# A change to a kernel

A Trainium2 kernel in raw Bass. Each change is traced through the code before it is run; then its result is given, and at the end why.

## The inputs

From the reference program:

~~~python
kernel_name = 'mk_flamingo_gated_d1_seqx_r8_33a254'
~~~

The reference program's inputs, by name, type and shape:

~~~text
x: float32 [16, 128, 256]
ctx_2048: float32 [16, 128, 256]
g_xattn: float32 [1]
g_ffn: float32 [1]
L0_xattn_ssm_kernel: float32 [16, 256]
L0_xattn_D: float32 [16]
L0_ffn_Wg: float32 [256, 8]
L0_ffn_W1: float32 [8, 256, 352]
L0_ffn_W3: float32 [8, 256, 352]
L0_ffn_W2: float32 [8, 352, 256]
L0_ffn_sw1: float32 [256, 352]
L0_ffn_sw3: float32 [256, 352]
L0_ffn_sw2: float32 [352, 256]
~~~

## The kernel

This version passes the check below. Parts that the changes do not touch are left out, as marked.

~~~python
from contextlib import ExitStack
import concourse.bass as bass
from concourse import mybir
F32 = mybir.dt.float32
F32R = mybir.dt.float32r
I32 = mybir.dt.int32
ALU = mybir.AluOpType
ACT = mybir.ActivationFunctionType
AX_X = mybir.AxisListType.X
P = 128
B, CH, L = 16, 128, 256
DH = 8
H = CH // DH
BLK = L // P
NG = 4
GB = B // NG
PL = BLK * GB
NPL = 36
KVH = NPL * PL
QPL = 12
CW = QPL * PL
E, HID, CAP = 8, 352, B * CH // 8
KPAD = L + P - 1
HC = (0, 128, HID - 128)
AGAIN = 2 * 128 - HC[2]
GUW, DW = 2 * 2 * HID, 3 * L
ROW = L + 2
HP = 3 * 128
SHW = 2 * 2 * HP
EPS = 1e-5
UNITS = H // 2
ROUNDED = (4, 5, 6, 7, 8, 10, 12, 14)
DOWN_SPLITS = [("shared", 4)] + [("expert", blk) for blk in ROUNDED if blk >= 8]
CONV = NG * UNITS
THREE_BANKS = 15
XRING, BRING = 4, 4
OUT_OF_RANGE = 4096.0
SPLIT_HIGH, SPLIT_SLOT = 9, 10
SETS = 5
SGS = 3
ROUTER_SLOT = 6
KVQ = 4 * KVH
KVRING = 5
REST_SLOT = 21
TERMS = 8
TURNS = 22
FULL_TERMS = 2
HEADS = 24
TROW = HEADS * 64
EXPERT_SPLIT_SLOT = CONV + 12
DOWN_SLOTS = {CONV + 5: 4, EXPERT_SPLIT_SLOT + 1: 8}
DOWN_LOW_SLOTS = {CONV + 5: 4, EXPERT_SPLIT_SLOT + 2: 8}
STEPS = {
    "ln1_stats": 1, "ln1_scale": 2, "ln1_apply": 2, "turn_q": 5,
    "turn_r0": 1, "turn_r1": 2, "residual0": 2, "residual1": 3, "ln2_stats": 3, "ln2_scale": 4, "ln2_apply": 5,
    "turn_xT": 6, "tokens_low": 7, "logits": 10, "exp": 10, "places": 12, "gate": 12, "scatter": 12,
}
FIRST_STEPS = {"ln2_stats": 3, "ln2_scale": 3, "ln2_apply": 4, "turn_xT": 7, "tokens_low": 8}
THIRD_STEPS = {"ln2_apply": 4, "logits": 9, "exp": 9, "places": 10, "gate": 10, "scatter": 10}
OWN_STEPS = (FIRST_STEPS, {}, THIRD_STEPS)
LAST_STEPS = {
    "turn_r0": 1, "turn_r1": 1, "residual0": 2, "residual1": 2, "ln2_stats": 2, "ln2_scale": 2, "ln2_apply": 2,
    "turn_xT": 4, "tokens_low": 5, "logits": 7, "exp": 7, "gate": 8, "places": 9, "scatter": 9,
}
SCATTER_REST = {24: 0, CONV: 1}
POOL_SUMS = [("ln1", g) for g in range(1, NG)]
PREPARING = ("ln1_stats", "ln1_scale", "ln1_apply", "turn_q")
def due(step, s):
    if step in PREPARING:
        g, late = divmod(s - STEPS[step], UNITS)
        return g + 1 if late == 0 and 0 < g + 1 < NG else -1
    if s == CONV + LAST_STEPS[step]:
        return NG - 1
    for g, own in enumerate(OWN_STEPS):
        if s == UNITS * (g + 1) + own.get(step, STEPS[step]):
            return g
    return -1
def kv_due(s):
    g, i = divmod(s, UNITS)
    return (g + 1, i // 2) if i % 2 == 0 and g + 1 < NG else (-1, 0)
def unit(s):
    g, i = divmod(s, UNITS)
    return g, (i + 4 * (g % 2)) % UNITS
def z_place(s):
    return s % 3 if s < THREE_BANKS else (s - THREE_BANKS) % 2
def z_before(s):
    return max((k for k in range(s) if z_place(k) == z_place(s)), default=-1)
def quarter(g, i):
    return (i + 2 * (g % 2)) % 4
def first_head(g, u):
    return 2 * u + 8 * (g % 2)
def terms_of(g):
    return TERMS if g < FULL_TERMS else TERMS // 2
def shared_uses():
    first = {8 * g + 16 + i - (g == 2): ("gu", 2 * g + i, 2) for g in range(NG - 1) for i in range(2)}
# ... lines 96 to 110 left out
SHARED_AT = shared_uses()
SLOTS = max(SHARED_AT) + 1
XE_SLOT = SLOTS - 2
def expert_uses():
    uses = []
    for n in range(8, 16):
        uses += [("gu", n, 0), ("gu", n, 1)]
        if n > 8:
            uses += [("y", n - 1, 0)]
        uses += [("gu", n, 2)]
    return uses + [("y", 15, 0)]
FU = [SHARED_AT[s] for s in sorted(SHARED_AT)]
SHARED_USES = len(FU)
WIDE_USES = sum(s < CONV + 2 for s in SHARED_AT)
FU += expert_uses()
FU_AT = {use: n for n, use in enumerate(FU)}
GU_SEQ = [use for use in FU if use[0] == "gu"]
GU_NUM = {use: n for n, use in enumerate(GU_SEQ)}
SPLIT_SEQ = [use for use in GU_SEQ if use[1] in ROUNDED]
SPLIT_NUM = {use: n for n, use in enumerate(SPLIT_SEQ)}
def use_ahead(n):
    k = max((m for m in range(n) if FU[m][0] == "gu"), default=-1)
    return FU[k] if k >= 0 and FU[k] in SPLIT_NUM and all(FU[m][0] != "gu" for m in range(k + 1, n)) and n == k + 1 else None
def down_number(blk):
    return 0 if blk < 8 else DOWN_SPLITS.index(("expert", blk))
def gu_last(blk):
    return max(FU_AT[("gu", blk, c)] for c in range(3))
def transposing_uses():
    uses = [("q", 0, 0), ("q", 0, 1)]
    for s in range(SLOTS):
        for what, step, parts in (("logits", "logits", (0,)), ("r", "turn_r0", (0,)), ("r", "turn_r1", (1,)), ("q", "turn_q", (0, 1)),
                                  ("xT", "turn_xT", (0, 1)), ("pos", "places", (0,))):
            if due(step, s) >= 0:
                uses += [(what, due(step, s), k) for k in parts]
    uses += [("xe", e, 0) for e in range(E)]
    return uses
TP = transposing_uses()
TP_AT = {use: n for n, use in enumerate(TP)}
BY_ACT = {"q": True, "xT": False, "xe": False, "r": False, "logits": False, "pos": False}
def build(nc, x, ctxt, kpad, skip_d, g_x, g_f, wg, w1, w3, w2, sw1, sw3, sw2, out):
    xd = nc.dram_tensor("xd_scratch", (E * CAP, ROW), F32, kind="Internal").ap()
    kskip = nc.dram_tensor("kskip_scratch", (H, KPAD), F32, kind="Internal").ap()
    out_rows = out.rearrange("b c l -> (b c) l")
    with ExitStack() as ctx:
        def sb(name, shape, dt=F32):
            return ctx.enter_context(nc.sbuf_tensor(name, shape, dt))
        def sem(name):
            return ctx.enter_context(nc.semaphore(name))
        x_sb = sb("x_sb", [P, B, L])
        with ExitStack() as convolving:
            ct = convolving.enter_context(nc.sbuf_tensor("ct", [P, 2, H * CW], F32))
            toep = convolving.enter_context(nc.sbuf_tensor("toep", [P, H, L], F32))
# ... lines 163 to 166 left out
        terms = sb("terms", [P, TERMS * TROW])
# ... lines 168 to 175 left out
        with ExitStack() as early:
            qr = early.enter_context(nc.sbuf_tensor("qr", [P, 2, H * QPL * PL], F32))
# ... lines 178 to 223 left out
        after, o = kv, 0
# ... lines 225 to 236 left out
        z = [ctx.enter_context(nc.psum_tensor(f"z{i}", [P, 2, 512], F32)) for i in range(2)]
        fbz = ctx.enter_context(nc.psum_tensor("fbz", [P, 2, 512], F32))
        fb = [fbz[:, i, :] for i in range(2)]
        z_banks = [*z, fbz]
        tp = [ctx.enter_context(nc.psum_tensor(f"tp{i}", [P, 512], F32)) for i in range(2)]
        x_in = [sem(f"x_in{g}") for g in range(NG)]
        ctx_in = [sem(f"ctx_in{g}") for g in range(NG)]
        ctx_first = sem("ctx_first")
# ... lines 245 to 254 left out
        small_in = sem("small_in")
        gates_in = sem("gates_in")
        gates_copied = sem("gates_copied")
        shared_gu_in = sem("shared_gu_in")
        shared_down_in = sem("shared_down_in")
        gu_in = [sem(f"gu_in{i}") for i in range(SETS)]
        down_in = [sem(f"down_in{i}") for i in range(SETS)]
        router_placed = sem("router_placed")
        lg_copied = sem("lg_copied")
        w_high = sem("w_high")
        w_low_dve = sem("w_low_dve")
        w_low_pool = sem("w_low_pool")
        xd_zeroed = sem("xd_zeroed")
        pool_consts = sem("pool_consts")
        dve_consts = sem("dve_consts")
        tanh_done = sem("tanh_done")
        skip_added = sem("skip_added")
        skip_stored = sem("skip_stored")
        kv_pool = sem("kv_pool")
        kv_dve = sem("kv_dve")
        kv_square = sem("kv_square")
        stats_done = sem("stats_done")
        rstd_done = sem("rstd_done")
        xn_done = sem("xn_done")
        xrow_done = sem("xrow_done")
        xrow_dve = sem("xrow_dve")
        q_done = sem("q_done")
        z_ready = sem("z_ready")
        prods = sem("prods")
        folded = sem("folded")
        expert_memory = sem("expert_memory")
        tp_ready = sem("tp_ready")
        tp_free_act = sem("tp_free_act")
        tp_free_dve = sem("tp_free_dve")
        f_ready = sem("f_ready")
        silu_done = sem("silu_done")
        x_high = sem("x_high")
        f_free = sem("f_free")
        hidden_high = sem("hidden_high")
        hidden_low = sem("hidden_low")
# ... lines 295 to 309 left out
        stored = [sem(f"stored{i}") for i in range(2)]
        def view(t, off, dims, parts=P):
            a = t[:]
            row = a.ap[0][0]
            return bass.AP(a.tensor, a.offset + off, [[row, parts], *dims])
        def tp_wait(eng, n):
            if n >= 2:
                by_act = BY_ACT[TP[n - 2][0]]
                count = sum(BY_ACT[TP[k][0]] == by_act for k in range(n - 1))
                eng.wait_ge(tp_free_act if by_act else tp_free_dve, count)
        def f_bank(n):
            if n < WIDE_USES:
                return fb[n % 2][:, :], n - 2
            m = n - WIDE_USES + WIDE_USES % 2
            k = m % 6
            bank = fb[k][:, :] if k < 2 else z[(k - 2) // 2][:, k % 2, :]
            if m < 2:
                return bank, n - 2
            return bank, (n - 6 if m >= 6 else None)
        def last_bank(t):
            return f_bank(len(FU) - 1 + t)[0]
        def plain(ap):
            return ap.bitcast(F32)
        def turned_high(eng, n):
            eng.wait_ge(x_high, sum(use[0] in ("xT", "xe") for use in TP[:n + 1]))
        def rows(blk, c):
            return HID - 256 if blk >= 8 and c == 2 else P
        def hidden(blk, c):
            return hL[:, blk % 4, :] if c == 2 else hT[:, blk % 2, c, :]
        def hidden_free(eng, blk, c):
            before = blk - (4 if c == 2 else 2)
            if before in ROUNDED:
                eng.wait_ge(hidden_low, SPLIT_NUM[("gu", before, c)] + 1)
            elif before >= 0:
                eng.wait_ge(f_ready, FU_AT[("y", before, 0)] + 1)
        def rounded_hidden(blk, c, low):
            return hid_tail[:, blk % 4, low, :] if c == 2 else hid_head[:, blk % 2, c, low, :]
        def rounded_down(blk, low, first=0, n=DW):
            return down_parts[:, down_number(blk) % 2, low, first:first + n]
        def raw_down(blk):
            return shared_down[:, :] if blk < 8 else down_set[(blk - 8) % SETS]
        def halves_ready(eng, blk):
            eng.wait_ge(hidden_low, 1 + max(SPLIT_NUM[("gu", blk, c)] for c in range(3)))
# ... lines 353 to 355 left out
        NORM_AT = {what: n for n, what in enumerate(norms)}
        def norm_read(eng, n):
            what, g = norms[n]
            eng.wait_ge(xn_done if what == "ln1" else xrow_done, g + 1)
            if n == 0:
                eng.wait_ge(xn_dve, 1)
        def load_rows(sp, e):
            if e == 0:
                for i in range(2):
                    sp.wait_ge(scattered[i], 16 * B // 2)
            if e >= XRING:
                sp.wait_ge(tp_ready, TP_AT[("xe", e - XRING, 0)] + 1)
                sp.wait_ge(tok_done, e - XRING + 1)
                sp.wait_ge(f_free, FU_AT[("y", 8 + e - XRING, 0)] + 1)
            sp.dma_start(xe[:, e % XRING, :, :],
                         xd[e * CAP:(e + 1) * CAP, :].rearrange("(t p) n -> p t n", p=P)).then_inc(xe_in[e % XRING], 16)
        def kv_planes(g, i, o, a, dims_kv, dims_ct):
            return (view(kv, (4 * g + i) % KVRING * KVQ + o, [[KVH, 4], *dims_kv]),
                    view(ct, (g % 2) * H * CW + 4 * quarter(g, i) * CW + a, [[CW, 4], *dims_ct]))
        def kv_products(eng, g, i, first, done):
            n = 4 - first
            dst, left = kv_planes(g, i, 64 * first, 0, [[64, n], [1, 64]], [[0, n], [1, 64]])
            _, right = kv_planes(g, i, 0, PL * first, [], [[PL, n], [1, 64]])
            eng.tensor_tensor(dst, left, right, ALU.mult)
            dst, left = kv_planes(g, i, 256, 0, [[1, 32]], [[1, 32]])
            _, right = kv_planes(g, i, 0, 32, [], [[1, 32]])
            eng.tensor_tensor(dst, left, right, ALU.mult).then_inc(done, 1)
        def kv_place_free(eng, g, i):
            eng.wait_ge(ctx_in[g], 16)
            if 4 * g + i >= KVRING:
                eng.wait_ge(z_ready, 2 * (4 * g + i - KVRING) + 2)
# ... lines 387 to 390 left out
            def mul(row, col, zo, qo, td, zd, qd):
                return eng.tensor_tensor(view(terms, t0 + row * TROW + col, [[64, 2], *td]),
                                         view(src, zo, [[512, 2], *zd]),
                                         view(qr, q0 + qo, [[CW, 2], *qd]), ALU.mult)
# ... lines 395 to 402 left out
        def _(sp):
            def load_ctx(g):
                if g >= 2:
                    sp.wait_ge(kv_pool, 4 * (g - 2) + 3)
                    sp.wait_ge(kv_square, 4 * (g - 2) + 3)
                    if g == 2:
                        sp.wait_ge(kv_dve, 1)
                sp.dma_start(ct[:, g % 2, :], ctxt[g]).then_inc(ctx_in[g], 16)
            def load_x(g):
                if g == 0:
                    for i, done in ((0, x_half), (2, x_in[0])):
                        sp.dma_start(x_sb[:, i:i + 2, :], x[i:i + 2].rearrange("b c l -> c b l")).then_inc(done, 16)
                    return
                sp.dma_start(x_sb[:, GB * g:GB * (g + 1), :],
                             x[GB * g:GB * (g + 1)].rearrange("b c l -> c b l")).then_inc(x_in[g], 16)
            def load_toeplitz(k):
                h, n = (4 * k, 4) if k else (2, 2)
                src = bass.AP(kskip.tensor, kskip.offset + h * KPAD, [[1, P], [KPAD, n], [1, L]])
                sp.dma_start(toep[:, h:h + n, :], src).then_inc(toep_in[k], 16)
            def load_gu(dst, a1, a3, done):
                for m, a in ((0, a1), (1, a3)):
                    sp.dma_start(dst[:, m * 2 * HID:(m + 1) * 2 * HID].rearrange("p (k n) -> p k n", k=2),
                                 a.rearrange("(k p) n -> p k n", p=P)).then_inc(done, 16)
            def load_shared_gu():
                raw = shared_gu[:, :].rearrange("p (m k n) -> p m k n", m=2, k=2)
                for m, a in ((0, sw1), (1, sw3)):
                    w = a.rearrange("(k p) n -> p k n", p=P)
                    sp.dma_start(raw[:, m, :, 0:2 * P], w[:, :, 0:2 * P]).then_inc(shared_gu_in, 16)
                    sp.dma_start(raw[:, m, :, 2 * P + AGAIN:HP], w[:, :, 2 * P:HID]).then_inc(shared_gu_in, 16)
            def load_tail(dst, a2, done, first):
                sp.dma_start(dst[:, 0:2 * L].rearrange("p (k n) -> p k n", k=2),
                             a2[0:256, :].rearrange("(k p) n -> p k n", p=P)).then_inc(done, 16)
                sp.dma_start(dst[first:first + HID - 256, 2 * L:3 * L], a2[256:HID, :]).then_inc(done, 16)
            def load_expert(e):
                if e == 0:
                    sp.wait_ge(tp_ready, TP_AT[("r", NG - 1, 1)] + 1)
                if e >= SETS:
                    sp.wait_ge(w_low_dve, e - SETS + 2)
                    sp.wait_ge(f_ready, FU_AT[("y", 8 + e - SETS, 0)] + 1)
                load_gu(gu_set[e % SETS], w1[e], w3[e], gu_in[e % SETS])
                load_tail(down_set[e % SETS], w2[e], down_in[e % SETS], 0)
# ... lines 444 to 467 left out
            for n in range(8):
                if n == 2:
                    for e in range(SETS):
                        load_expert(e)
                sp.wait_ge(f_free, FU_AT[("y", n, 0)] + 1)
                sp.dma_start(out[2 * n:2 * n + 2].rearrange("b c l -> c b l"),
                             x_sb[:, 2 * n:2 * n + 2, :]).then_inc(base_stored, 16)
# ... lines 475 to 484 left out
        def _(pool):
            linked = [0]
            def chain(ins):
                linked[0] += 1
                ins.then_inc(plink, 1)
                pool.wait_ge(plink, linked[0])
            def scale_and_bias(n):
                pool.wait_ge(stats_done, n + 1)
                if n >= 1:
                    norm_read(pool, n - 1)
                if norms[n] in POOL_SUMS:
                    chain(pool.tensor_scalar(veps[:, :], mv[:, :, 1], EPS, None, ALU.add))
                    pool.tensor_scalar(mneg[:, :], mv[:, :, 0], -1.0, None, ALU.mult)
                chain(pool.tensor_tensor(rstd[:, :], veps[:, :], mhalf[:, :], ALU.pow))
                pool.tensor_tensor(nbias[:, :], mneg[:, :], rstd[:, :], ALU.mult).then_inc(rstd_done, 1)
# ... lines 500 to 503 left out
            pool.affine_select(out=anti[:, :], in_=anti[:, :], compare_op=ALU.not_equal, fill=1.0, base=1 - P,
                               pattern=[[1, P]], channel_multiplier=1).then_inc(pool_consts, 1)
            chain(pool.memset(rstd[:, :], 1.0))
            chain(pool.tensor_tensor(rstd[:, :], rstd[:, :], rstd[:, :], ALU.pow))
            pool.wait_ge(dve_consts, 5)
            scale_and_bias(0)
            kv_place_free(pool, 0, 1)
            for c in range(1, 4):
                kv_products(pool, 0, c, 1, kv_pool)
            scale_and_bias(1)
            pool.affine_select(out=tri[:, :], in_=ones[:, :], compare_op=ALU.is_ge, fill=0.0, base=-1,
                               pattern=[[1, P]], channel_multiplier=-1).then_inc(pool_consts, 1)
            pool.iota(ebase[:, :, :], pattern=[[0, GB], [CAP, E]], base=0, channel_multiplier=0,
                      allow_small_or_imprecise_dtypes=True).then_inc(pool_consts, 1)
            pool.iota(prio[:, :, :], pattern=[[0, GB], [-1, E]], base=E, channel_multiplier=0,
                      allow_small_or_imprecise_dtypes=True).then_inc(pool_consts, 1)
            def fold(s):
                g, u = unit(s)
                pool.wait_ge(prods, s + 1)
                low, high = (view(terms, first_head(g, u) * 64 + i * 4 * TROW, [[TROW, 4], [1, 128]])
                             for i in range(2))
                pool.tensor_tensor(low, low, high, ALU.add).then_inc(folded, 1)
            def scatter(g, parts):
                for b in parts:
                    n = GB * g + b
                    pool.indirect_dma_start(
                        out=xd, out_offset=bass.IndirectOffsetOnAxis(ap=dest[:, n:n + 1], axis=0),
                        in_=xrow[:, g % 2, b, :], in_offset=None, bounds_check=E * CAP - 1,
                        oob_is_err=False).then_inc(scattered[g % 2], 16)
            def split_up():
                pool.wait_ge(w_high, 1)
                up = slice(2 * HP, 4 * HP)
                pool.tensor_tensor(wl_gu[0][:, up], shared_gu[:, up], plain(wh_gu[0][:, up]),
                                   ALU.subtract).then_inc(w_low_pool, 1)
            for s in range(SLOTS):
                g, i = kv_due(s)
                if g >= 0:
                    kv_place_free(pool, g, i)
                    kv_products(pool, g, i, 1, kv_pool)
                if 1 <= s <= CONV and unit(s - 1)[0] >= FULL_TERMS:
                    fold(s - 1)
                for what in ("ln1", "ln2"):
                    if due(what + "_scale", s) >= 0 and (what, due(what + "_scale", s)) != ("ln1", 1):
                        scale_and_bias(NORM_AT[(what, due(what + "_scale", s))])
                if s == SLOTS - 1:
                    pool.wait_ge(z_ready, CONV)
                    pool.memset(bg[:, :, :, :], 0.0).then_inc(pool_consts, 1)
                g = due("scatter", s)
                if s in SCATTER_REST:
# ... lines 553 to 566 left out
            def gather(e):
                pool.wait_ge(tok_done, e + 1)
                if e == 0:
                    pool.wait_ge(base_stored, 16 * 8)
                    pool.wait_ge(pool_consts, 6)
                if e >= BRING:
                    pool.wait_ge(f_free, FU_AT[("y", 8 + e - BRING, 0)] + 1)
                for t in range(2):
                    pool.indirect_dma_start(
                        out=bg[:, e % BRING, t, :], out_offset=None, in_=out_rows,
                        in_offset=bass.IndirectOffsetOnAxis(ap=tok[:, e, t:t + 1], axis=0),
                        bounds_check=B * CH - 1, oob_is_err=False).then_inc(gathered[e % BRING], 16)
            gather(0)
            for e in range(E):
                if e + 1 < E:
                    gather(e + 1)
                for t in range(2):
                    pool.wait_ge(f_free, FU_AT[("y", 8 + e, 0)] + 1 + (t if e == E - 1 else 0))
                    pool.indirect_dma_start(
                        out=out_rows, out_offset=bass.IndirectOffsetOnAxis(ap=tok[:, e, t:t + 1], axis=0),
# ... lines 587 to 589 left out
        def _(act):
            def normalise(n, dst, free):
                what, g = norms[n]
                act.wait_ge(rstd_done, n + 1)
                free()
                for b in range(2 if n in (0, len(norms) - 1) else GB):
                    last = act.activation(dst(b), x_sb[:, GB * g + b, :], ACT.Identity,
                                          bias=nbias[:, b:b + 1], scale=rstd[:, b:b + 1])
                last.then_inc(xn_done if what == "ln1" else xrow_done, 1)
            def norm1(g):
                def free():
                    if g >= 1:
                        act.wait_ge(tp_ready, TP_AT[("q", g - 1, 1)] + 1)
                normalise(NORM_AT[("ln1", g)], lambda b: xn[:, b, :], free)
            def norm2(g):
                def free():
                    if g == 1:
                        act.wait_ge(xd_zeroed, 16 * 4)
                    if g >= 2:
                        act.wait_ge(scattered[g % 2], 16 * GB)
                normalise(NORM_AT[("ln2", g)], lambda b: xrow[:, g % 2, b, 0:L], free)
            def squares(g, i):
                kv_place_free(act, g, i)
                dst, src = kv_planes(g, i, 0, 0, [[1, 64]], [[1, 64]])
                act.activation(dst, src, ACT.Square).then_inc(kv_square, 1)
            def q_copy(g):
                o = (g % 2) * H * QPL * PL
                if g >= 2:
                    act.wait_ge(prods, UNITS * (g - 1))
                for k in range(BLK):
                    n = TP_AT[("q", g, k)]
# ... lines 621 to 625 left out
                act.activation(view(qr, o + DH * PL, [[QPL * PL, H], [1, 4 * PL]]),
                               view(qr, o, [[QPL * PL, H], [1, 4 * PL]]), ACT.Copy).then_inc(q_done, 1)
            def xT_high(g):
                if g >= 2:
                    act.wait_ge(f_ready, gu_last(2 * (g - 2) + 1) + 1)
                for k in range(2):
                    n = TP_AT[("xT", g, k)]
                    act.wait_ge(tp_ready, n + 1)
                    act.activation(xTh[:, g % 2, k, :], tp[n % 2][:, :], ACT.Copy).then_inc(x_high, 1)
            def exponentials(g):
                act.wait_ge(shifted, g + 1)
                if g >= 1:
                    act.wait_ge(gate_done, g)
                act.activation(ex[:, :, :], sh[:, :, :], ACT.Exp).then_inc(exp_done, 1)
            def silu(n):
                kind, blk, c = FU[n]
                if kind != "gu":
                    return
                k = GU_NUM[FU[n]]
                act.wait_ge(f_ready, n + 1)
                if k >= SGS:
                    act.wait_ge(f_free, FU_AT[GU_SEQ[k - SGS]] + 1)
                bank, _ = f_bank(n)
                if blk < 8 and c == 2:
                    if blk >= 2:
                        act.wait_ge(tp_ready, TP_AT[("logits", blk // 2 - 1, 0)] + 1)
                    act.activation(lgT[:, blk % 2 * 256:(blk % 2 + 1) * 256], bank[0:E, 0:256],
                                   ACT.Copy).then_inc(lg_copied, 1)
                n = rows(blk, c)
                act.activation(sg[0:n, k % SGS, :], bank[0:n, 0:256], ACT.Silu).then_inc(silu_done, 1)
            def hidden_to_high(n):
                use = use_ahead(n)
                if use is None:
                    return
                _, blk, c = use
                act.wait_ge(f_free, FU_AT[use] + 1)
                act.wait_ge(z_ready, CONV)
                before = blk - (4 if c == 2 else 2)
                if before in ROUNDED:
                    act.wait_ge(f_ready, FU_AT[("y", before, 0)] + 1)
                k = rows(blk, c)
                act.activation(rounded_hidden(blk, c, 0)[0:k], hidden(blk, c)[0:k], ACT.Copy).then_inc(hidden_high, 1)
            def down_to_high(blk):
                w = down_number(blk)
                act.wait_ge(z_ready, CONV)
                if blk < 8:
                    act.wait_ge(shared_down_in, 32)
                else:
                    act.wait_ge(down_in[(blk - 8) % SETS], 32 * ((blk - 8) // SETS + 1))
                if w >= 2:
                    last = 7 if w == 2 else DOWN_SPLITS[w - 2][1]
                    act.wait_ge(f_ready, FU_AT[("y", last, 0)] + 1)
                act.activation(rounded_down(blk, 0), raw_down(blk), ACT.Copy).then_inc(down_high, 1)
            def xe_high(e):
                n = TP_AT[("xe", e, 0)]
                act.wait_ge(tp_ready, n + 1)
                act.wait_ge(f_ready, gu_last((5, 7)[e] if e < 2 else 8 + e - 2) + 1)
                act.activation(xTh[:, e % 2, :, 0:CAP], tp[n % 2][:, :].rearrange("p (k n) -> p k n", k=2),
                               ACT.Copy).then_inc(x_high, 1)
            def weights_high(w):
# ... lines 686 to 692 left out
                if e == 0:
                    act.wait_ge(prods, CONV)
                else:
                    act.wait_ge(f_ready, gu_last(8 + e - 2) + 1)
                act.activation(wh_gu[w % 2][:, 0:GUW], gu_set[e % SETS], ACT.Copy).then_inc(w_high, 1)
            act.dma_start(kp[:, :], kpad).then_inc(skip_in, 16)
            act.dma_start(dcol[:, :], bass.AP(skip_d.tensor, skip_d.offset, [[1, H], [1, 1]])).then_inc(skip_in, 16)
            act.dma_start(ct[:, 0, 0:4 * CW], ctxt[0, :, 0:4 * CW]).then_inc(ctx_first, 16)
            act.dma_start(gates[:, 0:1], bass.AP(g_x.tensor, g_x.offset, [[0, 1], [1, 1]])).then_inc(gates_in, 16)
            act.dma_start(gates[:, 1:2], bass.AP(g_f.tensor, g_f.offset, [[0, 1], [1, 1]])).then_inc(gates_in, 16)
# ... lines 703 to 755 left out
        def _(dve):
            linked = [0]
            def chain(ins):
                linked[0] += 1
                ins.then_inc(link, 1)
                dve.wait_ge(link, linked[0])
            def norm_stats(n, first=0):
                what, g = norms[n]
                if n >= 1:
                    dve.wait_ge(rstd_done, n)
                for b in range(first, GB):
                    if n == 0 and b % 2 == 0:
                        dve.wait_ge(x_in[0] if b else x_half, 16)
                    ins = dve.bn_stats(stats[:, b, :], x_sb[:, GB * g + b, :])
                chain(ins)
                for b in range(GB):
                    ins = dve.bn_aggr(mv[:, b, :], stats[:, b, :])
                if norms[n] in POOL_SUMS:
                    ins.then_inc(stats_done, 1)
                    return
                chain(ins)
                dve.tensor_scalar(veps[:, :], mv[:, :, 1], EPS, None, ALU.add)
                dve.tensor_scalar(mneg[:, :], mv[:, :, 0], -1.0, None, ALU.mult).then_inc(stats_done, 1)
            def last_norm():
                g = NG - 1
                dve.wait_ge(rstd_done, len(norms))
                dve.wait_ge(scattered[g % 2], 16 * GB)
                for b in range(2, GB):
                    ins = dve.tensor_scalar(xrow[:, g % 2, b, 0:L], x_sb[:, GB * g + b, :], rstd[:, b:b + 1],
                                            nbias[:, b:b + 1], ALU.mult, ALU.add)
                ins.then_inc(xrow_dve, 1)
            def products(s):
                g, i = divmod(s, UNITS)
                dve.wait_ge(z_ready, s + 1)
                dve.wait_ge(q_done, g + 1)
                before = g - 2 if i < 4 else g - 1
                if before >= 0 and i % 4 == 0:
                    dve.wait_ge(tp_ready, TP_AT[("r", before, 1)] + 1)
                multiply(dve, s, z_banks[z_place(s)]).then_inc(prods, 1)
            def first_residual(g, k):
                n = TP_AT[("r", g, k)]
                dve.wait_ge(tp_ready, n + 1)
                if g == 0 and k == 0:
                    dve.wait_ge(tanh_done, 1)
                xb = x_sb[:, GB * g + 2 * k:GB * g + 2 * k + 2, :].rearrange("p b l -> p (b l)")
                ins = dve.scalar_tensor_tensor(out=xb, in0=tp[n % 2][:, :], scalar=tg[:, 0:1], in1=xb,
                                               op0=ALU.mult, op1=ALU.add)
                ins.then_inc(tp_free_dve, 1)
                dve.wait_ge(tp_free_dve, sum(not BY_ACT[k[0]] for k in TP[:n + 1]))
            def bcast(t):
                return view(t, 0, [[1, GB], [0, E]])
# ... lines 807 to 832 left out
            def gate(g):
                dve.wait_ge(exp_done, g + 1)
                chain(dve.tensor_reduce(se[:, :], ex[:, :, :], AX_X, ALU.add))
                chain(dve.reciprocal(gp[:, :], se[:, :]))
                if g == 1:
                    dve.wait_ge(xd_zeroed, 16 * 4)
                if g >= 2:
                    dve.wait_ge(scattered[g % 2], 16 * GB)
                dve.tensor_scalar(xrow[:, g % 2, :, L], gp[:, :], tg[:, 1:2], None,
                                  ALU.mult).then_inc(gate_done, 1)
            def slot_of_token(g):
                n = TP_AT[("pos", g, 0)]
                pos = view(tp[n % 2], 0, [[E, GB], [1, E]])
                dve.wait_ge(tp_ready, n + 1)
                dve.tensor_tensor(t2[:, :, :], pos, oh[:, GB * g:GB * (g + 1), :], ALU.mult).then_inc(tp_free_dve, 1)
                dve.wait_ge(tp_free_dve, sum(not BY_ACT[k[0]] for k in TP[:n + 1]))
                chain(dve.tensor_reduce(slotf[:, :], t2[:, :, :], AX_X, ALU.add))
                dve.tensor_tensor(mine[:, :], mine[:, :], slotf[:, :], ALU.add)
                chain(dve.tensor_scalar(over[:, :], slotf[:, :], float(CAP), OUT_OF_RANGE, ALU.is_ge, ALU.mult))
                dve.scalar_tensor_tensor(out=dest[:, GB * g:GB * (g + 1)], in0=over[:, :], scalar=0.0, in1=mine[:, :],
                                         op0=ALU.add, op1=ALU.add).then_inc(dest_done, 1)
            def feed_forward(n):
                kind, blk, c = FU[n]
                bank, _ = f_bank(n)
                if kind == "gu":
# ... lines 858 to 861 left out
                    dve.tensor_tensor(hidden(blk, c)[0:n, :], bank[0:n, 256:512], sg[0:n, k % SGS, :],
                                      ALU.mult).then_inc(f_free, 1)
                elif blk < 8:
                    dve.wait_ge(f_ready, n + 1)
                    xb = x_sb[:, 2 * blk:2 * blk + 2, :].rearrange("p b l -> p (b l)")
                    dve.scalar_tensor_tensor(out=xb, in0=bank, scalar=tg[:, 1:2], in1=xb,
                                             op0=ALU.mult, op1=ALU.add).then_inc(f_free, 1)
                else:
                    e = blk - 8
                    dve.wait_ge(f_ready, n + 1)
                    dve.wait_ge(gathered[e % BRING], 32 * (e // BRING + 1))
                    if e >= 2:
                        dve.wait_ge(stored[e % 2], 32 * (e // 2))
                    for t in range(2):
                        last = n == len(FU) - 1
                        if last:
                            dve.wait_ge(f_ready, n + 1 + t)
                        ins = dve.scalar_tensor_tensor(
                            out=fin[:, e % 2, t, :], in0=last_bank(t)[:, 0:L] if last else bank[:, t * L:(t + 1) * L],
                            scalar=xe[:, e % XRING, t, L:L + 1], in1=bg[:, e % BRING, t, :],
                            op0=ALU.mult, op1=ALU.add)
                        if last or t == 1:
                            ins.then_inc(f_free, 1)
            def hidden_to_low(n):
                use = use_ahead(n)
                if use is None:
                    return
                _, blk, c = use
                k = SPLIT_NUM[use] + 1
                dve.wait_ge(hidden_high, k)
                n = rows(blk, c)
                dve.tensor_tensor(rounded_hidden(blk, c, 1)[0:n], hidden(blk, c)[0:n],
                                  plain(rounded_hidden(blk, c, 0)[0:n]), ALU.subtract).then_inc(hidden_low, 1)
            def down_to_low(blk):
                dve.wait_ge(down_high, down_number(blk) + 1)
                dve.tensor_tensor(rounded_down(blk, 1), raw_down(blk), plain(rounded_down(blk, 0)),
                                  ALU.subtract).then_inc(down_low, 1)
            def turned_low(g, k):
                n = TP_AT[("xT", g, k)]
                turned_high(dve, n)
                dve.tensor_tensor(xTl[:, g % 2, k, :], tp[n % 2][:, :], plain(xTh[:, g % 2, k, :]),
                                  ALU.subtract).then_inc(tp_free_dve, 1)
            def expert_tokens_low(e):
                n = TP_AT[("xe", e, 0)]
                turned_high(dve, n)
                dve.tensor_tensor(xTl[:, e % 2, :, 0:CAP], tp[n % 2][:, :].rearrange("p (k n) -> p k n", k=2),
                                  plain(xTh[:, e % 2, :, 0:CAP]), ALU.subtract).then_inc(tp_free_dve, 1)
            def weights_low(w):
                dve.wait_ge(w_high, w + 1)
                raw, cols = (shared_gu, slice(0, 2 * HP)) if w == 0 else (gu_set[(w - 1) % SETS], slice(0, GUW))
                dve.tensor_tensor(wl_gu[w % 2][:, cols], raw[:, cols], plain(wh_gu[w % 2][:, cols]),
                                  ALU.subtract).then_inc(w_low_dve, 1)
            def tokens_of_slots(e):
                dve.wait_ge(xe_in[e % XRING], 16 * (e // XRING + 1))
                v = xe[:, e % XRING, :, L + 1]
                chain(dve.tensor_scalar(tv[:, :], v, 0.0, OUT_OF_RANGE, ALU.is_equal, ALU.mult))
                ins = dve.scalar_tensor_tensor(out=tok[:, e, :], in0=tv[:, :], scalar=-1.0, in1=v,
                                               op0=ALU.add, op1=ALU.add)
                ins.then_inc(tok_done, 1)
                dve.wait_ge(tok_done, e + 1)
# ... lines 922 to 924 left out
            dve.memset(acc[:, 0, :], 0.0).then_inc(dve_consts, 1)
            dve.memset(shared_down[0:AGAIN, 2 * L:3 * L], 0.0).then_inc(dve_consts, 1)
            dve.memset(pads, 0.0).then_inc(dve_consts, 1)
            dve.wait_ge(dve_consts, 5)
            dve.wait_ge(skip_in, 32)
            dve.tensor_tensor(kp[:, P - 1:P], kp[:, P - 1:P], dcol[:, :], ALU.add).then_inc(skip_added, 1)
            dve.wait_ge(pool_consts, 1)
            dve.tensor_scalar(d_of[:, :], ident[0:H, 0:2], dcol[:, 0:1], None, ALU.mult).then_inc(d_chosen, 1)
            norm_stats(0)
            dve.wait_ge(ctx_first, 16)
            kv_products(dve, 0, 0, 0, kv_dve)
            dve.wait_ge(rstd_done, 1)
            for b in range(2, GB):
                ins = dve.tensor_scalar(xn[:, b, :], x_sb[:, b, :], rstd[:, b:b + 1], nbias[:, b:b + 1], ALU.mult, ALU.add)
            ins.then_inc(xn_dve, 1)
            dve.wait_ge(anti_turned, 1)
            dve.wait_ge(d_in, 1)
            dve.wait_ge(toep_first, 16)
            for h in range(2):
                dve.scalar_tensor_tensor(out=toep[:, h, 0:P], in0=fb[0][:, 0:P], scalar=d_bc[:, h:h + 1],
                                         in1=toep[:, h, 0:P], op0=ALU.mult, op1=ALU.add).then_inc(diag_added, 1)
            for s in range(SLOTS):
                for k in range(2):
                    if due(f"residual{k}", s) >= 0:
                        first_residual(due(f"residual{k}", s), k)
# ... lines 950 to 1003 left out
        def _(pe):
            def convolve(s):
                g, u = unit(s)
                i = s % UNITS // 2
                if g == 0 and i == 0:
                    pe.wait_ge(kv_dve, 1)
                else:
                    pe.wait_ge(kv_pool, 4 * g + i)
                    pe.wait_ge(kv_square, 4 * g + i)
                if s == 0:
                    pe.wait_ge(diag_added, 2)
                elif g == 0 and (s == 1 or u % 2 == 0):
                    pe.wait_ge(toep_in[u // 2], 16)
                if z_before(s) >= 0:
                    pe.wait_ge(prods, z_before(s) + 1)
                elif z_place(s) == 2:
                    pe.wait_ge(gates_copied, 1)
                zs = z_banks[z_place(s)]
                for k in range(2):
                    h = 2 * u + k
                    o = (4 * g + i) % KVRING * KVQ + h % 4 * KVH
                    pe.matmul(view(zs, k * 512 + GB, [[PL, NPL], [1, GB]]), toep[:, h, P:2 * P],
                              view(kv, o, [[PL, NPL], [1, GB]]), start=True, stop=False,
                              skip_group_check=True)
                    mm = pe.matmul(zs[:, k, 0:KVH], toep[:, h, 0:P], view(kv, o, [[1, KVH]]),
                                   start=False, stop=True, skip_group_check=True)
                mm.then_inc(z_ready, 1)
            def turn_q(g):
                pe.wait_ge(xn_done, g + 1)
                if g == 0:
                    pe.wait_ge(xn_dve, 1)
                for k in range(BLK):
                    n = TP_AT[("q", g, k)]
                    tp_wait(pe, n)
                    for b in range(GB):
                        mm = pe.transpose(tp[n % 2][:, b * P:(b + 1) * P], xn[:, b, k * P:(k + 1) * P], ident[:, :])
                    mm.then_inc(tp_ready, 1)
            def turn_r(g, k):
                pe.wait_ge(prods, UNITS * (g + 1))
                if g >= FULL_TERMS:
                    pe.wait_ge(folded, UNITS * (g + 1 - FULL_TERMS))
                n = TP_AT[("r", g, k)]
                tp_wait(pe, n)
                for j in range(2 * BLK):
                    b, blk = 2 * k + j // BLK, j % BLK
                    for t in range(terms_of(g)):
                        src = view(terms, t * TROW + first_head(g, 0) * 64 + blk * GB + b, [[PL, CH]])
                        mm = pe.matmul(tp[n % 2][:, j * P:(j + 1) * P], src, ident[:, :], is_transpose=True,
                                       start=(t == 0), stop=(t == terms_of(g) - 1))
                mm.then_inc(tp_ready, 1)
            def turn_xT(g):
                pe.wait_ge(xrow_done, g + 1)
                if g == NG - 1:
                    pe.wait_ge(xrow_dve, 1)
                for k in range(2):
                    n = TP_AT[("xT", g, k)]
                    tp_wait(pe, n)
                    for b in range(GB):
                        mm = pe.transpose(tp[n % 2][:, b * P:(b + 1) * P],
                                          xrow[:, g % 2, b, k * P:(k + 1) * P], ident[:, :])
                    mm.then_inc(tp_ready, 1)
            def wait_xT(g):
                pe.wait_ge(tp_free_dve, sum(not BY_ACT[k[0]] for k in TP[:TP_AT[("xT", g, 1)] + 1]))
            def logits(g):
                n = TP_AT[("logits", g, 0)]
                tp_wait(pe, n)
                pe.wait_ge(lg_copied, 2 * (g + 1))
                for b in range(GB):
                    mm = pe.transpose(tp[n % 2][:, b * E:(b + 1) * E], lgT[:, b * P:(b + 1) * P], ident[0:E, 0:E])
                mm.then_inc(tp_ready, 1)
            def places(g):
                n = TP_AT[("pos", g, 0)]
                tp_wait(pe, n)
                pe.wait_ge(onehot, g + 1)
                if g == 0:
                    pe.wait_ge(pool_consts, 3)
                o = tp[n % 2][:, 0:GB * E]
                pe.matmul(o, tri[:, :], oh[:, GB * g:GB * (g + 1), :].rearrange("p b e -> p (b e)"),
                          start=True, stop=False)
                pe.matmul(o, ones[:, :], acc[:, GB * g:GB * (g + 1), :].rearrange("p b e -> p (b e)"),
                          start=False, stop=True).then_inc(tp_ready, 1)
            def feed_forward(n):
                kind, blk, c = FU[n]
                bank, before = f_bank(n)
                if before is None:
                    pe.wait_ge(prods, CONV)
                elif before >= 0:
                    pe.wait_ge(f_free, before + 1)
                else:
                    pe.wait_ge(prods, THREE_BANKS)
                e = blk - 8
                if kind == "gu":
# ... lines 1096 to 1104 left out
                    first = (blk % 2) * 256 if e < 0 else 0
                    for m in range(2):
                        for k in range(2):
                            col = (m * 2 + k) * (HP if e < 0 else HID) + c * P
                            for j, (wt, xt) in enumerate(((wh_gu, xTh), (wl_gu, xTh), (wh_gu, xTl))):
                                mm = pe.matmul(bank[0:rows(blk, c), m * 256:(m + 1) * 256],
                                               wt[w % 2][:, col:col + rows(blk, c)],
                                               xt[:, place, k, first:first + 256],
                                               start=(k == 0 and j == 0), stop=(k == 1 and j == 2))
                    mm.then_inc(f_ready, 1)
                elif n == len(FU) - 1:
                    pe.wait_ge(down_in[e % SETS], 32 * (e // SETS + 1))
                    pe.wait_ge(f_free, f_bank(n + 1)[1] + 1)
                    for t, c in ((0, 0), (0, 1), (1, 0), (0, 2), (1, 1), (1, 2)):
                        pe.wait_ge(f_free, FU_AT[("gu", blk, c)] + 1)
                        mm = pe.matmul(last_bank(t)[:, 0:L], hidden(blk, c)[0:rows(blk, c), t * P:(t + 1) * P],
                                       down_set[e % SETS][0:rows(blk, c), c * L:(c + 1) * L],
                                       start=(c == 0), stop=(c == 2))
                        if c == 2:
                            mm.then_inc(f_ready, 1)
                elif blk in ROUNDED:
                    halves_ready(pe, blk)
                    pe.wait_ge(down_low, down_number(blk) + 1)
                    for t in range(2):
                        for c in range(3):
                            for j, (h_low, d_low) in enumerate(((0, 0), (0, 1), (1, 0))):
                                mm = pe.matmul(bank[:, t * L:(t + 1) * L],
                                               rounded_hidden(blk, c, h_low)[0:rows(blk, c), t * P:(t + 1) * P],
                                               rounded_down(blk, d_low, c * L, L)[0:rows(blk, c), :],
                                               start=(c == 0 and j == 0), stop=(c == 2 and j == 2))
                    mm.then_inc(f_ready, 1)
                else:
                    pe.wait_ge(f_free, gu_last(blk) + 1)
                    if e < 0:
                        pe.wait_ge(shared_down_in, 32)
# ... lines 1140 to 1142 left out
                    for t in range(2):
                        for c in range(3):
                            mm = pe.matmul(bank[:, t * L:(t + 1) * L],
                                           hidden(blk, c)[0:rows(blk, c), t * P:(t + 1) * P],
                                           down[0:rows(blk, c), c * L:(c + 1) * L], start=(c == 0), stop=(c == 2))
                    mm.then_inc(f_ready, 1)
            def turn_xe(e):
                n = TP_AT[("xe", e, 0)]
                tp_wait(pe, n)
                pe.wait_ge(xe_in[e % XRING], 16 * (e // XRING + 1))
                for k in range(2):
                    for t in range(2):
                        mm = pe.transpose(tp[n % 2][:, k * CAP + t * P:k * CAP + (t + 1) * P],
                                          xe[:, e % XRING, t, k * P:(k + 1) * P], ident[:, :])
                mm.then_inc(tp_ready, 1)
            pe.wait_ge(pool_consts, 2)
            pe.transpose(fb[0][:, 0:P], anti[:, :], ident[:, :]).then_inc(anti_turned, 1)
            def turns(n):
                for _ in range(n):
                    pe.transpose(tp[1][:, 0:P], ident[:, :], ident[:, :])
            turns(TURNS)
            pe.wait_ge(dve_consts, 2)
            pe.wait_ge(d_chosen, 1)
            pe.matmul(fb[1][:, 0:2], ones[0:H, :], d_of[:, :], start=True, stop=True).then_inc(spread, 1)
            turns(TURNS)
            turn_q(0)
            convolve(0)
            pe.wait_ge(d_in, 1)
            pe.wait_ge(gates_in, 32)
            pe.matmul(fb[1][:, 2:4], ones[0:1, :], gates[:, :], start=True, stop=True).then_inc(spread, 1)
            for s in range(SLOTS):
                if 1 <= s < CONV:
                    convolve(s)
                if s in SHARED_AT:
# ... lines 1177 to 1206 left out
def kernel(**inputs):
    import concourse.bacc as bacc
    from concourse.bass_utils import run_bass_kernel_spmd
    nc = bacc.Bacc("TRN2", target_bir_lowering=False, num_devices=1)
    arrays = lay_out(inputs)
    args = [nc.dram_tensor(name, v.shape, F32, kind="ExternalInput").ap() for name, v in arrays.items()]
    out = nc.dram_tensor("out", (B, CH, L), F32, kind="ExternalOutput").ap()
    build(nc, *args, out)
    r = run_bass_kernel_spmd(nc, [arrays], core_ids=[0])
    return r.results[0]["out"]
~~~

## The check

Each version is built for the chip and then run in the instruction-level simulator with its race detector on. The run must end, and the outputs must be finite and agree with the reference within bounds. A version can fail by a data race, a semaphore race, a deadlock, NaN or inf, wrong values, a read of memory that it has not written, or a refusal by the build. The simulator fills memory that was never written with NaN and refuses most reads of bytes that still belong to an earlier tile. The race detector takes semaphore waits and drains, with what follows from them, as order. Queue order serves between TensorE's matmuls and transposes, except in the row-tile case below; on another engine it does not order a compute instruction's write after an earlier compute instruction's read, whatever the distance. It also counts as data races, when nothing orders them, two engines on one PSUM bank and 32-partition quadrant, reads included; two matmuls from different row tiles of one tiling mode into one bank and quadrant; and two Pool instructions in which different Q7 cores both read or both write the same 16 partitions, the cores being counted from each operand's start partition. A wait on an engine's compute instruction covers its earlier compute instructions. Most reads of SBUF or PSUM bytes last written under another tensor's name are refused, padding included.

## Change 1, to the kernel above

~~~diff
--- before.py
+++ after.py
@@ -43,8 +43,10 @@
 KVRING = 5
 REST_SLOT = 21
 TERMS = 8
-TURNS = 22
-FULL_TERMS = 2
+TURNS, TURNS_BEHIND = 22, 13
+FULL_TERMS = 1
+SUMS = {4: (0, 4), 7: (4, 3)}
+SUMMED = 7
 HEADS = 24
 TROW = HEADS * 64
 EXPERT_SPLIT_SLOT = CONV + 12
@@ -55,7 +57,7 @@
     "turn_r0": 1, "turn_r1": 2, "residual0": 2, "residual1": 3, "ln2_stats": 3, "ln2_scale": 4, "ln2_apply": 5,
     "turn_xT": 6, "tokens_low": 7, "logits": 10, "exp": 10, "places": 12, "gate": 12, "scatter": 12,
 }
-FIRST_STEPS = {"ln2_stats": 3, "ln2_scale": 3, "ln2_apply": 4, "turn_xT": 7, "tokens_low": 8}
+FIRST_STEPS = {"ln2_stats": 3, "ln2_scale": 3, "ln2_apply": 4, "turn_xT": 7, "tokens_low": 7}
 THIRD_STEPS = {"ln2_apply": 4, "logits": 9, "exp": 9, "places": 10, "gate": 10, "scatter": 10}
 OWN_STEPS = (FIRST_STEPS, {}, THIRD_STEPS)
 LAST_STEPS = {
@@ -261,6 +263,7 @@
         down_in = [sem(f"down_in{i}") for i in range(SETS)]
         router_placed = sem("router_placed")
         lg_copied = sem("lg_copied")
+        router_ready = sem("router_ready")
         w_high = sem("w_high")
         w_low_dve = sem("w_low_dve")
         w_low_pool = sem("w_low_pool")
@@ -282,6 +285,7 @@
         z_ready = sem("z_ready")
         prods = sem("prods")
         folded = sem("folded")
+        summed = sem("summed")
         expert_memory = sem("expert_memory")
         tp_ready = sem("tp_ready")
         tp_free_act = sem("tp_free_act")
@@ -510,19 +514,24 @@
             kv_place_free(pool, 0, 1)
             for c in range(1, 4):
                 kv_products(pool, 0, c, 1, kv_pool)
-            scale_and_bias(1)
             pool.affine_select(out=tri[:, :], in_=ones[:, :], compare_op=ALU.is_ge, fill=0.0, base=-1,
                                pattern=[[1, P]], channel_multiplier=-1).then_inc(pool_consts, 1)
             pool.iota(ebase[:, :, :], pattern=[[0, GB], [CAP, E]], base=0, channel_multiplier=0,
                       allow_small_or_imprecise_dtypes=True).then_inc(pool_consts, 1)
             pool.iota(prio[:, :, :], pattern=[[0, GB], [-1, E]], base=E, channel_multiplier=0,
                       allow_small_or_imprecise_dtypes=True).then_inc(pool_consts, 1)
+            scale_and_bias(1)
             def fold(s):
                 g, u = unit(s)
                 pool.wait_ge(prods, s + 1)
                 low, high = (view(terms, first_head(g, u) * 64 + i * 4 * TROW, [[TROW, 4], [1, 128]])
                              for i in range(2))
                 pool.tensor_tensor(low, low, high, ALU.add).then_inc(folded, 1)
+            def sum_rows(g, first, n):
+                pool.wait_ge(prods, UNITS * g + first + n)
+                low, high = (view(terms, first_head(g, unit(UNITS * g + first)[1]) * 64 + i * 4 * TROW,
+                                  [[TROW, 4], [1, 128 * n]]) for i in range(2))
+                pool.dma_start(low, high, accum_op=ALU.add).then_inc(summed, 16)
             def scatter(g, parts):
                 for b in parts:
                     n = GB * g + b
@@ -536,11 +545,15 @@
                 pool.tensor_tensor(wl_gu[0][:, up], shared_gu[:, up], plain(wh_gu[0][:, up]),
                                    ALU.subtract).then_inc(w_low_pool, 1)
             for s in range(SLOTS):
+                if s - UNITS in SUMS:
+                    sum_rows(1, *SUMS[s - UNITS])
+                if s == UNITS + SUMMED + 1:
+                    fold(s - 1)
                 g, i = kv_due(s)
                 if g >= 0:
                     kv_place_free(pool, g, i)
                     kv_products(pool, g, i, 1, kv_pool)
-                if 1 <= s <= CONV and unit(s - 1)[0] >= FULL_TERMS:
+                if UNITS + SUMMED + 1 < s <= CONV:
                     fold(s - 1)
                 for what in ("ln1", "ln2"):
                     if due(what + "_scale", s) >= 0 and (what, due(what + "_scale", s)) != ("ln1", 1):
@@ -642,15 +655,16 @@
                 if kind != "gu":
                     return
                 k = GU_NUM[FU[n]]
-                act.wait_ge(f_ready, n + 1)
-                if k >= SGS:
-                    act.wait_ge(f_free, FU_AT[GU_SEQ[k - SGS]] + 1)
                 bank, _ = f_bank(n)
                 if blk < 8 and c == 2:
+                    act.wait_ge(router_ready, blk + 1)
                     if blk >= 2:
                         act.wait_ge(tp_ready, TP_AT[("logits", blk // 2 - 1, 0)] + 1)
                     act.activation(lgT[:, blk % 2 * 256:(blk % 2 + 1) * 256], bank[0:E, 0:256],
                                    ACT.Copy).then_inc(lg_copied, 1)
+                act.wait_ge(f_ready, n + 1)
+                if k >= SGS:
+                    act.wait_ge(f_free, FU_AT[GU_SEQ[k - SGS]] + 1)
                 n = rows(blk, c)
                 act.activation(sg[0:n, k % SGS, :], bank[0:n, 0:256], ACT.Silu).then_inc(silu_done, 1)
             def hidden_to_high(n):
@@ -931,12 +945,12 @@
             dve.wait_ge(pool_consts, 1)
             dve.tensor_scalar(d_of[:, :], ident[0:H, 0:2], dcol[:, 0:1], None, ALU.mult).then_inc(d_chosen, 1)
             norm_stats(0)
-            dve.wait_ge(ctx_first, 16)
-            kv_products(dve, 0, 0, 0, kv_dve)
             dve.wait_ge(rstd_done, 1)
             for b in range(2, GB):
                 ins = dve.tensor_scalar(xn[:, b, :], x_sb[:, b, :], rstd[:, b:b + 1], nbias[:, b:b + 1], ALU.mult, ALU.add)
             ins.then_inc(xn_dve, 1)
+            dve.wait_ge(ctx_first, 16)
+            kv_products(dve, 0, 0, 0, kv_dve)
             dve.wait_ge(anti_turned, 1)
             dve.wait_ge(d_in, 1)
             dve.wait_ge(toep_first, 16)
@@ -1041,7 +1055,8 @@
             def turn_r(g, k):
                 pe.wait_ge(prods, UNITS * (g + 1))
                 if g >= FULL_TERMS:
-                    pe.wait_ge(folded, UNITS * (g + 1 - FULL_TERMS))
+                    pe.wait_ge(summed, 16 * len(SUMS))
+                    pe.wait_ge(folded, UNITS * g - SUMMED)
                 n = TP_AT[("r", g, k)]
                 tp_wait(pe, n)
                 for j in range(2 * BLK):
@@ -1111,6 +1126,8 @@
                                                wt[w % 2][:, col:col + rows(blk, c)],
                                                xt[:, place, k, first:first + 256],
                                                start=(k == 0 and j == 0), stop=(k == 1 and j == 2))
+                        if m == 0 and e < 0 and c == 2:
+                            mm.then_inc(router_ready, 1)
                     mm.then_inc(f_ready, 1)
                 elif n == len(FU) - 1:
                     pe.wait_ge(down_in[e % SETS], 32 * (e // SETS + 1))
@@ -1164,7 +1181,7 @@
             pe.wait_ge(dve_consts, 2)
             pe.wait_ge(d_chosen, 1)
             pe.matmul(fb[1][:, 0:2], ones[0:H, :], d_of[:, :], start=True, stop=True).then_inc(spread, 1)
-            turns(TURNS)
+            turns(TURNS_BEHIND)
             turn_q(0)
             convolve(0)
             pe.wait_ge(d_in, 1)
~~~

### Trace

1. Hunks in order.
- Constants: `TURNS_BEHIND` 13, `FULL_TERMS` 2 to 1 (so `terms_of(1)` goes from 8 to 4), new `SUMS`, `SUMMED`.
- `FIRST_STEPS["tokens_low"]` 8 to 7: group 0's step moves from slot 16 to slot 15.
- New semaphores `router_ready` and `summed`.
- Pool preamble: `scale_and_bias(1)` moves behind the `tri`, `ebase`, `prio` writes (`pool_consts`).
- New `sum_rows`: an accumulating DMA from rows 4-7 of `terms` onto rows 0-3, incrementing `summed` by 16.
- Pool loop: `sum_rows` at s = 12 and 15, `fold(15)` at s = 16 ahead of `kv_products`, later folds for 16 < s <= 32.
- `silu`: the copy from `bank[0:E, 0:256]` to `lgT` waits on `router_ready` instead of `f_ready`.
- VectorE preamble: `kv_products(dve, 0, 0, 0, kv_dve)` moves behind the `xn` writes.
- `turn_r`: waits on `summed` 32 and `folded` `8g - 7`.
- TensorE `feed_forward`: `router_ready` is incremented after the m = 0 half.
- The second `turns` call runs 13 transposes.

2. The router copy, writer side. For a "gu" use TensorE runs `for m in range(2)`, six matmuls each, into `bank[0:rows(blk, c), m * 256:(m + 1) * 256]`. For blk < 8, `rows` returns P = 128, so all four quadrants are written. `bank` comes from `f_bank`: either `fb[i]`, which is `fbz[:, i, :]`, or `z[..][:, k % 2, :]`. Each is 512 fp32 columns, 2048 bytes per partition, one bank. So m = 0 fills columns 0-255 and m = 1 fills columns 256-511 of the same bank. The new `mm.then_inc(router_ready, 1)` sits on the sixth matmul; `f_ready` sits on the twelfth.

3. Reader side. For ("gu", 0, 2), due at slot 16 by the printed line of `shared_uses`, ScalarE runs `act.wait_ge(router_ready, blk + 1)`, value 1, and then reads `bank[0:E, 0:256]`: partitions 0-7, quadrant 0. The value 1 is reached when matmul 6 completes. Is the read ordered against matmuls 7-12, which write quadrant 0 of that bank?
- Matmuls before the read: this needs a wait on matmul 12 or later. `act.wait_ge(f_ready, n + 1)` now stands after the copy. For blk 0 and 1 the `tp_ready` wait is skipped by `if blk >= 2`. Waits earlier in ScalarE's stream, such as `xT_high`'s on the xT transposes, cover TensorE work of earlier slots, so they lie before it.
- Read before the matmuls: TensorE has no wait between m = 0 and m = 1. Its only `lg_copied` wait is in `logits`, later.
Neither direction has an order.

4. Do disjoint columns save it? The Trainium skill, page "PSUM — Partial Sum Buffer", states that a different address in the same bank and quadrant still collides, and that guarding goes by bank and quadrant. The check counts two engines on one bank and quadrant as a data race, reads included. The ScalarE read of columns 0-255 and the TensorE writes of columns 256-511 meet in quadrant 0 with no semaphore between them. This pair exists on every schedule.

5. Middle and last trips. For blk = 2 the extra wait is `tp_ready` for ("logits", 0), a transpose of group 0 due at 8 + 10 = slot 18, before ("gu", 2, 2) at slot 24; it says nothing of matmuls 7-12 of this use. For blk = 4, 5 the slots are 31 and 33. Blocks 6 and 7 are placed in lines left out. `router_ready` rises by one per shared c = 2 use, in block order for the printed entries, and matmuls complete in program order, so the count names one increment; no semaphore race arises from it.

6. `sum_rows`, indices. Group 1: `unit(8 + i)` gives u = (i + 4) % 8, `first_head(1, u)` = 2u + 8. First call, s = 12, (0, 4): waits `prods` 12; u = 4, head 16, columns 1024 to 1024 + 512 = 1536 = `TROW`. These are slots 8-11, u 4-7. Second call, s = 15, (4, 3): waits `prods` 15; u = 0, head 8, columns 512-895, slots 12-14. `fold(15)`: u = 3, head 14, columns 896-1023. Group 1's range 512-1535 is covered once, without overlap, and the highest offset is 7·1536 + 1535, inside 8·1536. The writes in `multiply` are left out. Both sides are SBUF with partitions in dim 0 and later steps inside the row, and the Trainium skill, page "DMA: Bandwidth & Descriptors", ties accumulation to the GpSimd queue, which is where it is issued.

7. Counts in `turn_r`. Folds are s - 1 = 15, then 16..31: 17 increments. g = 1 needs 8 - 7 = 1, met by `fold(15)`; g = 2 needs 9, met by `fold(23)`; g = 3 needs 17, met by `fold(31)`. `summed` 32 is the full total of both DMAs, so any mix of partial increments reaches it only with all data landed. Reuse of these columns: `products(16)` waits on ("r", 0, 1) and writes heads from 0 to 7, outside the DMAs' range; `products(20)` writes heads 8-15 after ("r", 1, 1), which follows `summed` 32. Heads 8-15 of group 0 are overwritten at slot 12 after ("r", 0, 1), and the second DMA follows `prods` 15.

8. Cycles on Pool. At s = 12 Pool waits for `prods` 12 before group 2's `kv_products` with i = 2. `convolve(11)` needs `kv_pool` 4 + 1 = 5, issued at s = 2. `ln2_scale` for group 0 is at s = 11, before that wait. At s = 16 `fold(15)` needs `products(15)`, whose `kv_pool` 7 came at s = 6. No wait points forward.

9. Preambles. `tri` reads `ones`, and `pool.wait_ge(dve_consts, 5)` still precedes it; the `pool_consts` order is unchanged. VectorE now waits `rstd_done` 1 first; `scale_and_bias(0)` needs only `stats_done` 1, already issued. `turn_q(0)` waits `xn_dve`, `convolve(0)` waits `kv_dve`, in the new order of production. The shorter `turns` drops no wait.

10. `tokens_low` at slot 15 shares the slot with `turn_xT` for group 0. `turned_low` waits `x_high`, which follows `tp_ready`. The loop bodies that order these within a slot are left out; on the printed lines the chain TensorE, ScalarE, VectorE runs one way.

11. Weighing. The DMA sums, fold counts and preamble moves close on printed waits. The order inside slot 15 and the builder's handling of the new DMA cannot be settled from the printed lines, and neither shows a fault. The fault of steps 3-4 is certain on every schedule and first arises at ("gu", 0, 2): a ScalarE read of a PSUM bank's quadrant 0 unordered against TensorE's m = 1 matmuls into it. The forecast is a failure by data race, a PSUM bank conflict.

Verdict before the run: it fails with a data race (chance of passing: 4 in 100).

### Result

The version failed with a data race.

~~~text
PsumBankConflict: PSUM bank conflict (core 0): Activation READ(fbz) and the earlier PE WRITE(fbz) both use PSUM bank 4, partitions 0-31, and nothing orders them: the earlier instruction is PE instruction #214 and engine Activation is only synchronized with PE instructions through #208.
Prior Instruction I-2199 :  PE Matmult out=[dt.float32@fbz_set+256:[[1024, 128], [1, 256]]] in=[dt.float32r@xTl_set+512:[[2048, 128], [1, 256]], dt.float32r@wh_gu0_set+1408:[[1536, 128], [1, 128]]] start_tensor_calc=False stop_tensor_calc=True tile_size=(128, 128) tile_position=(0, 0)  update:S[f_ready]++1
Current Instruction I-616 : ACT Activation wait:S[router_ready]>=1 out=[dt.float32@lgT_set:[[512, 8], [1, 256]]] in=[dt.float32@fbz_set:[[1024, 8], [1, 256]], 0, 1, 0] func=ActivationFunctionType.Copy  update:S[lg_copied]++1
~~~

## Trying a fix

Steps 2-4 found it. The message's PE I-2199 is the twelfth matmul, writing `fbz` from column 256; Activation I-616 reads `fbz` columns 0-255 on 8 partitions after `router_ready` 1. Both use bank 4, partitions 0-31; ScalarE is synchronized only through #208, six before #214.

~~~diff
--- before.py
+++ after.py
@@ -264,5 +264,4 @@
         router_placed = sem("router_placed")
         lg_copied = sem("lg_copied")
-        router_ready = sem("router_ready")
         w_high = sem("w_high")
         w_low_dve = sem("w_low_dve")
@@ -658,5 +657,5 @@
                 bank, _ = f_bank(n)
                 if blk < 8 and c == 2:
-                    act.wait_ge(router_ready, blk + 1)
+                    act.wait_ge(f_ready, n + 1)
                     if blk >= 2:
                         act.wait_ge(tp_ready, TP_AT[("logits", blk // 2 - 1, 0)] + 1)
@@ -1127,6 +1126,4 @@
                                                xt[:, place, k, first:first + 256],
                                                start=(k == 0 and j == 0), stop=(k == 1 and j == 2))
-                        if m == 0 and e < 0 and c == 2:
-                            mm.then_inc(router_ready, 1)
                     mm.then_inc(f_ready, 1)
                 elif n == len(FU) - 1:
~~~

`f_ready` reaches n + 1 on matmul 12, so every shared c = 2 copy follows both halves of its bank. The copy still stands ahead of the `f_free` wait, as the change wanted. TensorE gains no wait, so no new cycle arises. The risk is a second fault behind the first: the accumulating DMAs, the fold counts or the left-out order inside slot 15. Their printed counts close, which weighs towards a pass. Chance of passing: 77 in 100.

The patched version passed the check.

The run confirms that the copy behind `f_ready` closes the conflict, and that nothing else in the change fails the check; the patched version was not run on a chip. This is a cure. It gives up the overlap of the `lgT` copy with the m = 1 matmuls, and keeps the copy ahead of the `f_free` wait. For blk < 8 and c == 2 the later `f_ready` wait is now redundant; the expert uses with c == 2 skip the copy and still need it. No other printed place needs mending.

## Why change 1 failed

The rule is in the Trainium skill, page "PSUM — Partial Sum Buffer": two engines on one bank and quadrant collide even at different columns. In the original kernel the `f_ready` wait stood before the copy and covered all twelve matmuls of both halves.

A chip could be harmed too (not run): by that page an overlap raises `PSUM_COLLISION`, status 1004, and the colliding reader mostly gets wrong data.

The trace in hindsight. The forecast before the first run was right; steps 3 and 4 decided it.

Step 5 is false in "the slots are 31 and 33": `8 * g + 16 + i - (g == 2)` gives 31 and 32. Step 7 is loose about the heads: one `products` call covers one unit of two heads, so heads 0-7 belong to slots 16-19 and heads 8-15 to slots 20-23; its order holds, since the wait stands at the first slot of each four.

Step 3 rested partly on left-out lines for ScalarE's earlier waits; the message confirms that none orders the copy after the second half. Step 6 lacked `multiply`, step 10 the loop bodies. The patched version differs from the failing one only by the `router_ready` lines and the wait in front of the copy, so the accumulating DMAs, the fold counts and the order inside slot 15 pass the build and the simulator together; no run tested any of them alone.

To carry over. When a wait before a PSUM read is moved to an earlier matmul, list every later matmul into the same bank and quadrant, whatever its columns, and check that a semaphore orders each against the read.
